# A change to a kernel

A Trainium2 kernel in raw Bass. Each change is traced through the code before it is run; then its result is given, and at the end why.

## The inputs

The reference program's inputs, by name, type and shape:

~~~text
x: float32 [2, 1024, 256]
cond_1024: float32 [2, 256]
L0_cond_weight: float32 [1, 256, 256, 1]
L0_ffn_weight: float32 [256, 256]
L0_ffn_aux_weight1: float32 [256, 256]
L0_ffn_aux_weight2: float32 [256, 256]
L0_ffn_bias: float32 [256]
L1_cond_Wq1: float32 [256, 256]
L1_cond_bq1: float32 [256]
L1_cond_Wq2: float32 [256, 256]
L1_cond_bq2: float32 [256]
L1_cond_Wk1: float32 [256, 256]
L1_cond_bk1: float32 [256]
L1_cond_Wk2: float32 [256, 256]
L1_cond_bk2: float32 [256]
L1_cond_Wv: float32 [512, 256]
L1_cond_bv: float32 [256]
L1_cond_alpha: float32 []
L1_ffn_clip_x: float32 [1]
L1_ffn_clip_down: float32 [1]
L1_ffn_w_gate: float32 [704, 256]
L1_ffn_w_up: float32 [704, 256]
L1_ffn_w_down: float32 [256, 704]
~~~

## The kernel

This version passes the check below. Parts that the changes do not touch are left out, as marked.

~~~python
import math
from contextlib import ExitStack
import concourse.bass as bass
from concourse import mybir
P = 128
B, L, D, I = 2, 1024, 256, 704
DC = D // P
NQ = L // D
TOK = B * L
NT = TOK // P
TPB = L // P
HALF = 512
NH = TOK // HALF
NG = NH
IF = I // P
IREST = I - IF * P
IC = IF + 1
QMAX = 127.0
MAGIC = 1.5 * 2.0 ** 23
MIX_SCALE = 1.0 / math.sqrt(D)
ATT_SCALE = 1.0 / math.sqrt(D)
# ... lines 22 to 28 left out
assert 2 * IREST == P and DC == 2 and B == 2
# ... lines 30 to 45 left out
def build_block(nc, x, cond, mix_w, l0_w, l0_a1, l0_a2, l0_bias, wq1, bq1, wq2, bq2, wk1, bk1, wk2, bk2,
                wv, bv, alpha, clip_x, clip_down, w_gate, w_up, w_down, out):
    extra, misc_order = misc_schedule()
    misc_at = {item: n for n, item in enumerate(misc_order)}
    def misc_reads(item):
        return sum(i[0] not in ("query", "value", "rank") for i in misc_order[:misc_at[item] + 1])
# ... lines 52 to 59 stand in the diff
    def sums(u):
        return 3 if u == 0 else 2 * (u + 1)
    pieces = [(0, 0, "dve", "pool"), (0, 1, "act", "act"), (0, 2, "dve", "pool"), (0, 3, "dve", "pool"),
              (0, 4, "act", "act"), (0, IF, "dve", "dve"),
              (1, 0, "dve", "pool"), (1, 1, "act", "act"), (1, 2, "dve", "pool"), (1, 3, "dve", "pool"),
# ... lines 65 to 78 left out
    with ExitStack() as ctx:
        def sb(name, shape, dt, scope=ctx):
            return scope.enter_context(nc.sbuf_tensor(name, shape, dt))
        def sem(name):
            return ctx.enter_context(nc.semaphore(name))
        ident = sb("ident", [P, P], F32)
        identb = sb("identb", [P, P], BF16)
        ones = sb("ones", [P, P], F32)
        rows = sb("rows", [16, P], F32)
        cols = sb("cols", [P, 16], F32)
        C_COND, C_BIAS, C_BQ1, C_BK1, C_BQ2, C_BK2, C_BV = 0, 4, 6, 8, 10, 12, 14
# ... lines 90 to 93 left out
        wvh = sb("wvh", [P, DC, VW], F32R)
        wvl = sb("wvl", [P, DC, VW], F32R)
        gh = sb("gh", [P, DC, D], F32R)
        gl = sb("gl", [P, DC, D], F32R)
        gateT = sb("gateT", [P, DC, I], BF16)
# ... lines 99 to 105 stand in the diff
        wmax = sb("wmax", [P, 14], F32)
        wsc = sb("wsc", [P, 14], F32)
        winv = sb("winv", [P, 14], F32)
        gus = sb("gus", [P, 12], F32)
        spread = sb("spread", [P, P], F32)
        x1T = sb("x1T", [P, NH, DC, HALF], F32)
        with ExitStack() as scope:
            xn = sb("xn", [P, B, DC, NQ * D], F32, scope)
        with ExitStack() as scope:
            yst = sb("yst", [P, NH, DC, HALF], F32, scope)
        prob = sb("prob", [P, 2, L], F32)
        pth = sb("pth", [P, 2, TPB, P], F32R)
        with ExitStack() as scope:
            cth = sb("cth", [P, 2, DC, HALF], F32R, scope)
            ctl = sb("ctl", [P, 2, DC, HALF], F32R, scope)
# ... lines 121 to 127 stand in the diff
            wq2s = sb("wq2s", [P, DC, D], F32, scope)
            wk2s = sb("wk2s", [P, DC, D], F32, scope)
            wq1s = sb("wq1s", [P, DC, D], F32, scope)
            wk1s = sb("wk1s", [P, DC, D], F32, scope)
        wfT = x1T[:, NH - 1, :, D:2 * D]
        wa1T = a1
        wqT, wkT = wf, wl
# ... lines 135 to 142 left out
        with ExitStack() as scope:
            xh = sb("xh", [P, B, DC, NQ * D], F32R, scope)
            xl = sb("xl", [P, B, DC, NQ * D], F32R, scope)
            x1h = sb("x1h", [P, B, DC, L], F32R, scope)
            x1l = sb("x1l", [P, B, DC, L], F32R, scope)
            vh = sb("vh", [P, NT, D], F32R, scope)
            vl = sb("vl", [P, NT, D], F32R, scope)
            with ExitStack() as inner:
                wTh = sb("wTh", [P, B, DC, D], F32R, inner)
                wTl = sb("wTl", [P, B, DC, D], F32R, inner)
# ... lines 153 to 167 left out
        ps = ctx.enter_context(nc.psum_tensor("ps", [P, 8, HALF], F32))
        MISC = 7
        own_bank = {("out", NT - 1): 6, ("down", 0): 4, ("down", 1): 5, ("up", 1): 7}
        def attended(j):
            return ps[:, 6, (j % 2) * D:(j % 2 + 1) * D] if j < NT - 1 else ps[:, 3, 0:D]
        def probT_bank(j, a):
            return a + (4 if j < NT - 1 else 0)
        EARLY_V = 12
        AMAX_BANK, HMAX_BANK, WSC_BANK, WARM_BANK = 1, 5, 6, 7
# ... lines 177 to 183 stand in the diff
                        ("rl", 2), ("am", 1), ("sx", 1), ("ix", 1), ("hm", 1), ("hs", 1),
                        ("ih", 1), ("dsc", 2), ("junk", 1)):
            cs[name] = (at, n)
            at += n
        assert at <= 160
        def col(name, i=0, n=1):
            a = cs[name][0] + i
            return small[:, a:a + n]
        def flat(t):
            return t.rearrange("p a b -> p (a b)")
        ld_rows, ld_scal, ld_y, ld_mix = sem("ld_rows"), sem("ld_scal"), sem("ld_y"), sem("ld_mix")
        ld_x0 = [[sem(f"ld_x0{h}{c}") for c in range(DC)] for h in range(2)]
        ld_x1 = [sem(f"ld_x1{c}") for c in range(DC)]
        ld_a1, ld_a2, ld_wf = sem("ld_a1"), sem("ld_a2"), sem("ld_wf")
# ... lines 198 to 206 stand in the diff
        m_ps, mh_ready, ml_ready = sem("m_ps"), sem("mh_ready"), sem("ml_ready")
        qkT_ps, wqT_ready, wkT_ready, g_ps = sem("qkT_ps"), sem("wqT_ready"), sem("wkT_ready"), sem("g_ps")
        gh_ready, gl_ready = sem("gh_ready"), sem("gl_ready")
        vec_ps, vec_ready, a1dot_ps = sem("vec_ps"), sem("vec_ready"), sem("a1dot_ps")
        za_ready, ea_ready = sem("za_ready"), sem("ea_ready")
# ... lines 212 to 240 left out
        def blocks(bank):
            return ps[:, bank, :].rearrange("p (c n) -> p c n", c=DC)
        def square(w):
            return w.rearrange("(c p) n -> p c n", p=P)
        def x_rows(b, c):
            return x[b].rearrange("(c p q) f -> c p (q f)", p=P, q=NQ)[c]
        def half(n):
            return slice((n % 2) * HALF, (n % 2 + 1) * HALF)
# ... lines 249 to 257 left out
        def multiplied(u):
            pool_has_it = u in POOL_UNITS
            return hid_pool if pool_has_it else hid_dve, units_upto(u, pool_has_it) + (not pool_has_it)
        block = ctx.enter_context(nc.Block())
# ... lines 262 to 269 stand in the diff
            for c in range(DC):
                sp.dma_start(xn[:, 0, c, half(1)], x_rows(0, c)[:, half(1)]).then_inc(ld_x0[1][c], 16)
            sp.dma_start(wq2s[:], square(wq2)).then_inc(ld_qk, 16)
            sp.dma_start(wk2s[:], square(wk2)).then_inc(ld_qk, 16)
            for c in range(DC):
                sp.dma_start(xn[:, 1, c, :], x_rows(1, c)).then_inc(ld_x1[c], 16)
            sp.dma_start(wq1s[:], square(wq1)).then_inc(ld_q1, 16)
            sp.dma_start(wk1s[:], square(wk1)).then_inc(ld_q1, 16)
            sp.dma_start(wvf[:], wv.rearrange("(c p) n -> p c n", p=P)).then_inc(ld_v, 16)
            sp.wait_ge(g_ps, 1)
            sp.wait_ge(vec_ps, 1)
            for w, wn in ((w_gate, wgn), (w_up, wun)):
                sp.dma_start(wn[:, 0:IF, :], w[0:IF * P, :].rearrange("(c p) n -> p c n", p=P)).then_inc(ld_ffn, 16)
                for side in range(2):
                    sp.dma_start(wn[side * IREST:(side + 1) * IREST, IF, :], w[IF * P:I, :]).then_inc(ld_ffn, 16)
            sp.dma_start(wdn[:], w_down.rearrange("(c p) n -> p c n", p=P)).then_inc(ld_ffn, 16)
            for n in range(NH):
                b, q0 = n // 2, 2 * (n % 2)
                for oc in range(DC):
                    if n < ROWS:
                        sp.wait_ge(y_ready, n * DC + oc + 1)
                    else:
                        sp.wait_ge(added[add_on(n, oc)], added_upto(n, oc))
                    sp.dma_start(out[b].rearrange("(c p q) f -> c p (q f)", p=P, q=NQ)[oc][:, q0 * D:(q0 + 2) * D],
                                 yst[:, n, oc, :]).then_inc(stored, 16)
# ... lines 295 to 310 stand in the diff
                for c in range(DC):
                    act.wait_ge(ld_x0[h][c], 16)
                    copy(xh[:, 0, c, half(h)], xn[:, 0, c, half(h)], xh_ready)
            def x1_hi(c):
                act.wait_ge(ld_x1[c], 16)
# ... lines 316 to 324 stand in the diff
                for c in range(DC):
                    act.wait_ge(h_ps, n * DC + c + 1)
                    act.activation(x1T[:, n, c, :], ps[:, 2 + c, :], ACT.Tanh,
                                   bias=cols[:, C_BIAS + c:C_BIAS + c + 1]).then_inc(tanh_ready, 1)
                for c in range(DC):
# ... lines 330 to 351 stand in the diff
            copy(wqT[:], blocks(6), wqT_ready)
            layer0_out(0)
# ... lines 354 to 366 stand in the diff
            def query_hi(g, c, src):
                act.activation(xh[:, g // 2, c, half(g)], src, ACT.Identity, bias=col("ucol", c)).then_inc(qh_ready, 1)
            layer0_out(2)
            for c in range(DC):
                act.wait_ge(q0_ps, c + 1)
                query_hi(0, c, ps[:, c, :])
            layer0_out(3)
            def value_hi(v, bank):
                copy(vh[:, v, :], ps[:, bank, 0:D], vh_ready)
            def softmax(j):
# ... lines 377 to 381 left out
                act.activation(prob[:, j % 2, :], ps[:, 2 * (j % 2):2 * (j % 2) + 2, :], ACT.Exp,
                               bias=col("nb", j % 2), scale=ATT_SCALE,
                               accum_out=col("ls", j % 4)).then_inc(p_ready, 1)
            def probT_hi(j):
                for a in range(2):
# ... lines 387 to 389 left out
                    copy(pth[:, j % 2, a * 4:(a + 1) * 4, :], ps[:, probT_bank(j, a), :], pth_ready)
            def out_hi(j):
                act.wait_ge(misc_ps, misc_at[("out", j)] + 1)
                act.wait_ge(rcol_ready, DC)
                for c in range(DC):
                    ins = act.activation(outT[:, c, j * P:(j + 1) * P], ps[:, own_bank.get(("out", j), MISC), c * P:(c + 1) * P], ACT.Identity,
                                         bias=col("rcol", c * B + j // TPB))
                ins.then_inc(misc_used, 1)
            def extra_read(item):
# ... lines 399 to 403 left out
                else:
                    src = ps[:, own_bank.get(item, MISC), :].bitcast(BF16)
                    kind, c = item
                    if kind == "down":
                        act.activation(downT[:, :, c * P:(c + 1) * P],
                                       src[:, 0:IC * P].rearrange("p (i n) -> p i n", i=IC),
                                       ACT.Copy).then_inc(misc_used, 1)
                    else:
                        act.activation((gateT if kind == "gate" else upT)[:, c, :], src[:, 0:I],
                                       ACT.Copy).then_inc(misc_used, 1)
# ... lines 414 to 432 left out
            act.activation(col("junk"), ones[:, 0:1], ACT.Silu)
# ... lines 434 to 439 left out
            act.activation(x_piece(xi, 0, 1), x_piece(outT, 0, 1), ACT.Copy, scale=col("ix")).then_inc(xi_act, 1)
            act.wait_ge(xi_act, 1)
            copy(x_piece(xq, 0, 1), x_piece(xi, 0, 1), xq_act)
            act.wait_ge(xi_dve, 2)
            copy(x_piece(xq, 1, 0), x_piece(xi, 1, 0), xq_act)
            act.wait_ge(scales_ready, 1)
            def silu(u, s=slice(0, L)):
                act.activation(sil[:, u % 4, s], flat(ps[:, 4 * (u % 2):4 * (u % 2) + 2, :])[:, s], ACT.Silu,
                               scale=gus[:, units[u][0]:units[u][0] + 1]).then_inc(sil_ready, 1)
            def up_copy(u):
# ... lines 450 to 453 left out
                act.activation(upc[:, m % 2, :], flat(ps[:, 4 * (u % 2) + 2:4 * (u % 2) + 4, :]), ACT.Copy,
                               scale=gus[:, up_row:up_row + 1]).then_inc(upc_ready, 1)
# ... lines 456 to 467 left out
            def rows_out(n, ocs=range(DC)):
                for oc in ocs:
                    act.wait_ge(y_ps, n * DC + oc + 1)
                    copy(yst[:, n, oc, :], ps[:, 4 + 2 * (n % 2) + oc, :], y_ready)
            for m in range((NH - ROWS) * DC):
                act.wait_ge(x1b_ps, m + 1)
                copy(yst[:, ROWS + m // DC, m % DC, :], ps[:, (0, 1, 4)[m % 3], :], x1n_ready)
            act.wait_ge(wbc_ps, 1)
            for k in range(2):
                copy(wbc[:, k, :], ps[:, WSC_BANK, 0:D], wbc_ready)
            act.wait_ge(ih_ready, 1)
            for q in pieces:
                if q[:2] == (NH - 1, 0):
                    rows_out(0)
                if q[2] == "act":
                    act.activation(piece_of(hi8, hir, q), piece_of(hid, hidr, q), ACT.Copy,
                                   scale=col("ih")).then_inc(rounded["act"], 1)
                if q[3] == "act":
                    act.wait_ge(rounded[q[2]], rounded_upto(q, q[2]))
                    copy(piece_of(hq, hqr, q), piece_of(hi8, hir, q), hq_ready["act"])
            rows_out(1)
        @block.vector
        def _(dve):
            steps = [0]
            def link(ins):
                steps[0] += 1
                ins.then_inc(dve_step, 1)
                dve.wait_ge(dve_step, steps[0])
# ... lines 496 to 513 stand in the diff
            link(dve.tensor_tensor(col("t0", 0, 4), col("r0", 0, 4), col("r0", 0, 4), ALU.mult))
            link(dve.tensor_tensor(col("t0", 0, 4), col("t0", 0, 4), col("s2", 0, 4), ALU.mult))
            link(dve.tensor_scalar(col("t0", 0, 4), col("t0", 0, 4), -0.5 * MIX_SCALE, 1.5 * MIX_SCALE, ALU.mult,
# ... lines 517 to 532 stand in the diff
                for c in range(DC):
                    dve.wait_ge(xT_ps, n * DC + c + 1)
                    dve.wait_ge(tanh_ready, n * DC + c + 1)
                    t = x1T[:, n, c, :]
# ... lines 537 to 552 stand in the diff
                link(dve.tensor_scalar(col("q1", 2 * c, 2), ps[:, 7, 4 + 2 * c:6 + 2 * c],
                                       cols[:, C_BQ1 + c:C_BQ1 + c + 1], None, ALU.add))
            for c in range(DC):
                dve.scalar_tensor_tensor(out=col("prod", 2 * c, 2), in0=ps[:, 7, 8 + 2 * c:10 + 2 * c],
                                         scalar=cols[:, C_BK1 + c:C_BK1 + c + 1], in1=col("q1", 2 * c, 2),
# ... lines 558 to 571 stand in the diff
            mixed_lo(3)
            dve.wait_ge(wv_ready, 4)
            for c in range(DC):
                low(wvl[:, c, 0:D], wvf[:, DC + c, :], wvh[:, c, 0:D], wv_ready)
                dve.scalar_tensor_tensor(out=wvl[:, c, D:VW], in0=ones[:, 0:2], scalar=col("wbcol", c),
                                         in1=wvh[:, c, D:VW].bitcast(F32), op0=ALU.mult,
                                         op1=ALU.subtract).then_inc(wv_ready, 1)
            def broadcast_softmax():
                dve.wait_ge(ea_ready, B)
# ... lines 581 to 590 left out
            def rank_one_vectors():
                xs = col("xs", 0, 8).rearrange("p (b h c) -> p b h c", b=B, h=2)
                link(dve.tensor_tensor(col("xsum", 0, 4).rearrange("p (b c) -> p b c", b=B), xs[:, :, 0, :],
                                       xs[:, :, 1, :], ALU.add))
                for b in range(B):
                    into = [col(v, 0, 4).rearrange("p (c b) -> p c b", b=B)[:, :, b] for v in ("vx", "vc")]
                    dve.tensor_scalar(into[0], col("xsum", b * DC, DC), col("nap", b), None,
                                      ALU.mult).then_inc(vxc_ready, 1)
                    dve.tensor_scalar(into[1], cols[:, C_COND + b * DC:C_COND + (b + 1) * DC], col("coef", b), None,
                                      ALU.mult).then_inc(vxc_ready, 1)
            def query_lo(g, c, src):
                dve.wait_ge(qh_ready, g * DC + c + 1)
                dve.scalar_tensor_tensor(out=xl[:, g // 2, c, half(g)], in0=src, scalar=col("ucol", c),
                                         in1=xh[:, g // 2, c, half(g)].bitcast(F32), op0=ALU.add,
                                         op1=ALU.subtract).then_inc(ql_ready, 1)
            layer0_add(2)
# ... lines 607 to 609 left out
            layer0_add(3)
            def value_lo(v, bank):
                dve.wait_ge(vh_ready, v + 1)
                dve.tensor_scalar(tcol[:, v:v + 1], ps[:, bank, D:D + 1], col("bb0"), None, ALU.add)
                low(vl[:, v, :], ps[:, bank, 0:D], vh[:, v, :], vl_ready)
            def row_max(j):
# ... lines 616 to 618 left out
                link(dve.tensor_reduce(col("mx", j % 2), flat(ps[:, 2 * (j % 2):2 * (j % 2) + 2, :]), X_AXIS, ALU.max))
                link(dve.tensor_tensor(col("m2", j % 2), col("mx", j % 2), tcol[:, j:j + 1], ALU.add))
                dve.tensor_scalar(col("nb", j % 2), col("m2", j % 2), tcol[:, j:j + 1], -ATT_SCALE, ALU.subtract,
                                  ALU.mult).then_inc(nb_ready, 1)
            def probT_lo(j):
                for a in range(2):
                    dve.wait_ge(pth_ready, 2 * j + a + 1)
                    low(flat(ptl[:, j % 2, a * 4:(a + 1) * 4, :]), ps[:, probT_bank(j, a), :],
                        flat(pth[:, j % 2, a * 4:(a + 1) * 4, :]), ptl_ready)
            def attention_out(j):
# ... lines 629 to 633 left out
                dve.tensor_scalar(on_s[:, j % 2, :], attended(j), col("rl", j % 2), None,
                                  ALU.mult).then_inc(o_ready, 1)
            def out_max(j):
                dve.wait_ge(misc_used, misc_reads(("out", j)))
                dve.tensor_reduce(amax[:, j:j + 1], outT[:, :, j * P:(j + 1) * P], mybir.AxisListType.XY, ALU.max,
                                  apply_absolute_value=True).then_inc(am_ready, 1)
            def ffn_weight_scales(k, part):
                dve.wait_ge(ld_ffn, 16 * 7)
                wn, at_col, n = ((wgn, 0, IC // 2), (wun, IC, IC // 2), (wdn, 2 * IC, DC // 2))[k]
                s = slice(at_col + part * n, at_col + (part + 1) * n)
# ... lines 644 to 655 left out
            for c in range(DC):
                dve.scalar_tensor_tensor(out=col("rcol", c * B, B), in0=col("coef", 0, 2),
                                         scalar=cols[:, C_BV + c:C_BV + c + 1],
# ... lines 659 to 692 left out
            link(dve.tensor_scalar(spread[:], ps[:, AMAX_BANK, 0:P], col("sg127", 0), None, ALU.mult, ALU.max,
                                   accum_out=col("sx")))
            dve.reciprocal(col("ix"), col("sx")).then_inc(ix_ready, 1)
            dve.wait_ge(ix_ready, 1)
            def x_round(n, c):
                dve.tensor_scalar(x_piece(xi, n, c), x_piece(outT, n, c), col("ix"), None,
# ... lines 699 to 709 left out
            def multiply(u, s=slice(0, L)):
                i, k = units[u][0], u % 2
                dve.scalar_tensor_tensor(out=hidden(u)[:, s], in0=flat(ps[:, 4 * k + 2:4 * k + 4, :])[:, s],
# ... lines 713 to 741 left out
            link(dve.tensor_scalar(spread[:], ps[:, HMAX_BANK, 0:P], col("sg127", 1), None, ALU.mult, ALU.max,
                                   accum_out=col("hs")))
# ... lines 744 to 780 left out
        def _(pool):
            pool.memset(ident[:], 0.0).then_inc(zeroed, 1)
            pool.wait_ge(zeroed, 1)
            pool.affine_select(out=ident[:], in_=ident[:], compare_op=ALU.not_equal, fill=1.0, base=0,
                               pattern=[[-1, P]], channel_multiplier=1).then_inc(ident_ready, 1)
            pool.wait_ge(ident_ready, 1)
            pool.tensor_copy(identb[:], ident[:]).then_inc(ident_ready, 1)
            vectors = [(0, cond.rearrange("b (c p) -> (b c) p", p=P))]
            vectors += [(at_row, v.rearrange("(c p) -> c p", p=P)) for at_row, v in
                        ((C_BIAS, l0_bias), (C_BQ1, bq1), (C_BK1, bk1), (C_BQ2, bq2), (C_BK2, bk2), (C_BV, bv))]
            def x_lo(b, c, s, part):
                pool.wait_ge(xh_ready, part)
                pool.tensor_tensor(xl[:, b, c, s], xn[:, b, c, s], xh[:, b, c, s].bitcast(F32),
                                   ALU.subtract).then_inc(xl_pool, 1)
            for at_row, v in vectors:
                pool.dma_start(rows[at_row:at_row + v.shape[0], :], v).then_inc(ld_rows, 16)
# ... lines 797 to 804 left out
            def x1_lo(n):
                for c in range(DC):
                    pool.wait_ge(x1h_ready, n * DC + c + 1)
                    pool.tensor_tensor(x1l[:, n // 2, c, half(n)], x1T[:, n, c, :],
                                       x1h[:, n // 2, c, half(n)].bitcast(F32), ALU.subtract).then_inc(x1l_ready, 1)
            x_lo(0, 0, half(0), 1)
            for c in range(DC):
                x_lo(0, c, half(1), DC + c + 1)
# ... lines 813 to 850 left out
        def _(pe):
            def square_T(bank, w):
                for i in range(DC):
                    for o in range(DC):
                        last = pe.transpose(ps[:, bank, i * D + o * P:i * D + (o + 1) * P], w[:, o, i * P:(i + 1) * P],
                                            ident[:])
                return last
            def square_mm(bank, aT, b):
                for m in range(DC):
                    for k in range(DC):
                        last = pe.matmul(ps[:, bank, m * D:(m + 1) * D], aT[:, k, m * P:(m + 1) * P], b[:, k, :],
                                         start=(k == 0), stop=(k == DC - 1))
                return last
            def keep_warm(bank, n):
                for _ in range(n):
                    pe.matmul(ps[:, bank, :], identb[:], gateT[:, 0, 0:HALF], start=True, stop=True)
            def three_passes(dst, operands, before=None):
                passes = [p for ah, al, bh, bl in operands for p in ((ah, bh), (ah, bl), (al, bh))]
                for n, (a, b) in enumerate(passes):
                    if before:
# ... lines 871 to 879 stand in the diff
                for c in range(DC):
                    if n >= 1:
                        pe.wait_ge(ctl_ready, (n - 1) * DC + c + 1)
                    for k in range(2):
                        f0 = (q0 + k) * D + c * P
                        last = three_passes(ps[:, c, k * D:(k + 1) * D],
# ... lines 886 to 891 stand in the diff
                    if n == 0:
                        for o in range(DC):
                            pe.wait_ge(ld_x0[0][o], 16)
                    else:
                        pe.wait_ge(x1T_ready, (n - 1) * DC + c + 1)
                    for k in range(2):
                        for o in range(DC):
                            f0 = (q0 + k) * D + c * P
                            last = pe.transpose(ps[:, 4 + c, k * D + o * P:k * D + (o + 1) * P],
                                                xn[:, b, o, f0:f0 + P], ident[:])
                    last.then_inc(xT_ps, 1)
            def project(n):
                pe.wait_ge(ctl_ready, DC * (n + 1))
                if n == 0:
                    pe.wait_ge(ml_ready, 1)
                for c in range(DC):
                    if n >= 1:
                        pe.wait_ge(tanh_ready, (n - 1) * DC + c + 1)
                    three_passes(ps[:, 2 + c, :], [(mh[:, k, c * P:(c + 1) * P], ml[:, k, c * P:(c + 1) * P],
# ... lines 911 to 966 stand in the diff
            def query(g, c, bank):
                b = g // 2
                pe.wait_ge(x1l_ready, DC * (g + 1))
                return three_passes(ps[:, bank, :], [(gh[:, k, c * P:(c + 1) * P], gl[:, k, c * P:(c + 1) * P],
                                                      x1h[:, b, k, half(g)], x1l[:, b, k, half(g)])
# ... lines 972 to 976 left out
            x_T(3)
            project(3)
# ... lines 979 to 984 left out
            def scores(j):
# ... lines 986 to 993 left out
                for a in range(2):
                    s = slice(a * HALF, (a + 1) * HALF)
                    last = three_passes(ps[:, 2 * (j % 2) + a, :],
                                        [(xh[:, b, k, t], xl[:, b, k, t], x1h[:, b, k, s], x1l[:, b, k, s])
                                         for k in range(DC)])
                last.then_inc(s_ps, 1)
            def prob_T(j):
                pe.wait_ge(p_ready, j + 1)
                for a in range(2):
# ... lines 1003 to 1006 left out
                    for k in range(4):
                        last = pe.transpose(ps[:, probT_bank(j, a), k * P:(k + 1) * P],
                                            prob[:, j % 2, (4 * a + k) * P:(4 * a + k + 1) * P], ident[:])
                    last.then_inc(t_ps, 1)
# ... lines 1011 to 1036 left out
            def out_T(j):
# ... lines 1038 to 1040 left out
                for c in range(DC):
                    last = pe.transpose(ps[:, own_bank.get(("out", j), MISC), c * P:(c + 1) * P], on_s[:, j % 2, c * P:(c + 1) * P], ident[:])
                last.then_inc(misc_ps, 1)
            def ffn_weight_T(kind, c):
# ... lines 1045 to 1047 left out
                for i in range(IC):
                    if k < 2:
                        m = P if i < IF else IREST
                        last = pe.transpose(dst[:, i * P:i * P + m], w8[k][0:m, i * D + c * P:i * D + (c + 1) * P],
                                            identb[0:m, 0:m])
                    elif i < IF:
                        last = pe.transpose(dst[:, i * P:(i + 1) * P], w8[k][:, c * I + i * P:c * I + (i + 1) * P],
                                            identb[:])
                    else:
                        pe.transpose(dst[:, i * P:(i + 1) * P], w8[k][:, (c + 1) * I - P:(c + 1) * I], identb[:])
                        last = pe.transpose(dst[0:IREST, i * P:(i + 1) * P], w8[k][:, (c + 1) * I - IREST:(c + 1) * I],
                                            identb[:])
                return last
            def do_extra(item):
                if own_bank.get(item, MISC) == MISC:
                    misc_turn(item)
                if item[0] == "query":
                    last = query(item[1], item[2], MISC)
                elif item[0] == "value":
                    last = value(item[1], MISC)
                elif item[0] == "rank":
                    last = rank_columns()
                else:
                    last = ffn_weight_T(*item)
                last.then_inc(misc_ps, 1)
# ... lines 1073 to 1083 left out
            def rank_columns():
                pe.wait_ge(vxc_ready, 2 * B)
                for m in range(DC):
                    for k in range(DC):
                        for n, (w, v) in enumerate(((wvf[:, DC + k, :], "vx"), (wvf[:, k, :], "vc"))):
                            last = pe.matmul(ps[:, MISC, 2 * m:2 * m + 2], w[:, m * P:(m + 1) * P], col(v, k * B, B),
                                             start=(k == 0 and n == 0), stop=(k == DC - 1 and n == 1))
                return last
# ... lines 1092 to 1113 left out
            def ffn_half(u, g, a):
                i, t0 = units[u]
                k = u % 2
                for side in range(1 if i < IF else 2):
                    lo, m = (0, P) if i < IF else (side * IREST, IREST)
                    t = t0 + side * L + a * HALF
# ... lines 1120 to 1126 left out
                    for c in range(DC):
                        last = pe.matmul(ps[lo:lo + m, 4 * k + 2 * g + a, :], (gateT, upT)[g][:, c, i * P:i * P + m],
                                         xq[:, c, t:t + HALF], start=(c == 0), stop=(c == DC - 1))
                return last.then_inc(up_ps if g else gate_ps, 1)
            def up_read(u):
                return (upc_ready, units_upto(u, True)) if u in POOL_UNITS else multiplied(u)
            def spread_max(column, bank):
                return pe.transpose(ps[:, bank, 0:P], column.broadcast_to([P, P]), ident[:])
# ... lines 1135 to 1155 left out
            for m in range((NH - ROWS) * DC):
# ... lines 1157 to 1159 left out
                for k in range(2):
                    for c in range(DC):
                        s = k * D + oc * P
                        last = pe.transpose(ps[:, (0, 1, 4)[m % 3], k * D + c * P:k * D + (c + 1) * P],
                                            x1T[:, n, c, s:s + P], ident[:])
                last.then_inc(x1b_ps, 1)
            pe.wait_ge(upc_ready, len(POOL_UNITS))
            for c in range(DC):
                last = pe.transpose(ps[:, WSC_BANK, c * P:(c + 1) * P],
                                    wsc[:, 12 + c:13 + c].broadcast_to([P, P]), ident[:])
            last.then_inc(wbc_ps, 1)
# ... lines 1171 to 1174 left out
            def down(n):
# ... lines 1176 to 1179 left out
                def product(i, c):
# ... lines 1181 to 1185 left out
                    return pe.matmul(dst, downT[side, IF, c * P:(c + 1) * P], hqr[side, half(n)], start=False,
# ... lines 1187 to 1191 left out
                def rows(i, oc):
                    for k in range(2):
# ... lines 1194 to 1198 left out
                        else:
                            side, t = slice(b * IREST, (b + 1) * IREST), n % 2 * HALF + at
                            last = pe.matmul(dst, hqr[side, t:t + P], downT[side, IF, :], start=False, stop=(k == 1))
                    if i == IF:
                        last.then_inc(rows_ps, 1)
                for i in range(IC):
                    piece_ready(i)
                    for c in range(DC):
                        if i == 0 and n >= 2:
                            pe.wait_ge(yT_ready, (n - 2) * DC + c + 1)
                        (product if n < ROWS else rows)(i, c)
            def rows_back(n):
# ... lines 1211 to 1213 left out
                for oc in range(DC):
                    for k in range(2):
                        for c in range(DC):
                            s = k * D + oc * P
                            last = pe.transpose(ps[:, 4 + 2 * (n % 2) + oc, k * D + c * P:k * D + (c + 1) * P],
                                                x1T[:, n, c, s:s + P], ident[:])
                    last.then_inc(y_ps, 1)
# ... lines 1221 to 1230 left out
def kernel(**inputs):
# ... lines 1232 to 1242 left out
    args.append(nc.dram_tensor("result", (B, L, D), F32, kind="ExternalOutput").ap())
# ... lines 1244 to 1246 left out
~~~

## The check

Each version is built for the chip and then run in the instruction-level simulator with its race detector on. The run must end, and the outputs must be finite and agree with the reference within bounds. A version can fail by a data race, a semaphore race, a deadlock, NaN or inf, wrong values, a read of memory that it has not written, or a refusal by the build. The simulator fills memory that was never written with NaN and refuses most reads of bytes that still belong to an earlier tile.

## Change 1, to the kernel above

~~~diff
--- before.py
+++ after.py
@@ -52,8 +52,7 @@
     units = [(i, tp * L) for tp in range(B) for i in range(IF)] + [(IF, 0)]
     NU = len(units)
     POOL_UNITS = [1, 3, 5, 7, 9]
-    WARM0 = 34
-    WARM1 = 8
+    WARM0, WARM1, WARM2 = 9, 4, 5
     AHEAD = 1
     def units_upto(u, on_pool):
         return sum((v in POOL_UNITS) == on_pool for v in range(u + 1))
@@ -99,7 +98,7 @@
         upT = sb("upT", [P, DC, I], BF16)
         downT = sb("downT", [P, IC, D], BF16)
         on_s = sb("on_s", [P, 2, D], F32)
-        ybc = on_s
+        yrows = on_s[0:B * DC, 0, 0:P]
         tcol = sb("tcol", [P, NT], F32)
         amax = sb("amax", [P, NT], F32)
         hmax = sb("hmax", [P, NU], F32)
@@ -121,7 +120,8 @@
         outT = sb("outT", [P, DC, TOK], F32)
         with ExitStack() as scope:
             wl = sb("wl", [P, DC, D], F32, scope)
-            wmix = sb("wmix", [P, B, DC, D], F32, scope)
+            diag = sb("diag", [P, B, DC, P], F32, scope)
+            wsq = sb("wsq", [P, DC, D], F32, scope)
             wf = sb("wf", [P, DC, D], F32, scope)
             a1 = sb("a1", [P, DC, D], F32, scope)
             a2 = sb("a2", [P, DC, D], F32, scope)
@@ -177,7 +177,7 @@
         wbc = on_s
         cs = {}
         at = 0
-        for name, n in (("ss", 4), ("s2", 4), ("rt", 4), ("r0", 4), ("t0", 4), ("dn", 4), ("ucol", 2), ("wbcol", 2),
+        for name, n in (("ycol", 4), ("y2", 4), ("s2", 4), ("rt", 4), ("r0", 4), ("t0", 4), ("dn", 4), ("ucol", 2), ("wbcol", 2),
                         ("q1", 4), ("prod", 4), ("bb", 2), ("bb0", 1), ("za", 2), ("zn", 2), ("ea", 2), ("se", 2),
                         ("re", 2), ("nap", 2), ("coef", 2), ("xs", 8), ("xsum", 4), ("vx", 4), ("vc", 4),
                         ("rcol", 4), ("ew", 2), ("sg", 2), ("sg127", 2), ("mx", 2), ("m2", 2), ("nb", 2), ("ls", 4),
@@ -198,9 +198,10 @@
         ld_qk, ld_v, ld_q1, ld_ffn = sem("ld_qk"), sem("ld_v"), sem("ld_q1"), sem("ld_ffn")
         zeroed, ident_ready, ones_ready = sem("zeroed"), sem("ident_ready"), sem("ones_ready")
         rowsT_ps, cols_ready = sem("rowsT_ps"), sem("cols_ready")
-        v_ready, ss_ready, s2_ready, rt_ready = (sem("v_ready"), sem("ss_ready"), sem("s2_ready"),
-                                                 sem("rt_ready"))
-        dn_ready, w_dve, w_act = sem("dn_ready"), sem("w_dve"), sem("w_act")
+        yT_raw_ps, ycol_ready, y2_ready = sem("yT_raw_ps"), sem("ycol_ready"), sem("y2_ready")
+        wl_ps, wsq_ready, ss_ps = sem("wl_ps"), sem("wsq_ready"), sem("ss_ps")
+        s2_ready, rt_ready = sem("s2_ready"), sem("rt_ready")
+        dn_ready, diag_ready = sem("dn_ready"), sem("diag_ready")
         wT_ps, wTh_ready, wTl_ready = sem("wT_ps"), sem("wTh_ready"), sem("wTl_ready")
         xh_ready, xl_dve, xl_pool = sem("xh_ready"), sem("xl_dve"), sem("xl_pool")
         wfT_ps, wfT_ready, wa1T_ps, wa1T_ready = sem("wfT_ps"), sem("wfT_ready"), sem("wa1T_ps"), sem("wa1T_ready")
@@ -262,8 +263,7 @@
         @block.sync
         def _(sp):
             sp.dma_start(wl[:], mix_w.rearrange("a (c p) n z -> p (a c) (n z)", p=P)).then_inc(ld_mix, 16)
-            for c in range(DC):
-                sp.dma_start(xn[:, 0, c, half(0)], x_rows(0, c)[:, half(0)]).then_inc(ld_x0[0][c], 16)
+            sp.dma_start(xn[:, 0, 1, half(0)], x_rows(0, 1)[:, half(0)]).then_inc(ld_x0[0][1], 16)
             sp.dma_start(wf[:], square(l0_w)).then_inc(ld_wf, 16)
             sp.dma_start(a1[:], square(l0_a1)).then_inc(ld_a1, 16)
             sp.dma_start(a2[:], square(l0_a2)).then_inc(ld_a2, 16)
@@ -295,16 +295,15 @@
             sp.wait_ge(stored, 16 * NH * DC)
         @block.scalar
         def _(act):
-            act.dma_start(ybc[:], cond.partition_broadcast(P)).then_inc(ld_y, 16)
+            act.dma_start(yrows, cond.rearrange("b (c p) -> (b c) p", p=P)).then_inc(ld_y, 16)
+            act.dma_start(xn[:, 0, 0, half(0)], x_rows(0, 0)[:, half(0)]).then_inc(ld_x0[0][0], 16)
             act.wait_ge(ones_ready, 1)
             act.activation(col("junk"), ones[:, 0:1], ACT.Sqrt)
             def copy(dst, src, ready):
                 act.activation(dst, src, ACT.Copy).then_inc(ready, 1)
             def row_norms():
-                for k in range(0, B * DC, 2):
-                    act.wait_ge(v_ready, k + 1)
-                    act.activation(outT[:, 0, k * D:(k + 1) * D], wmix[:, k // DC, k % DC, :], ACT.Square,
-                                   accum_out=col("ss", k)).then_inc(ss_ready, 1)
+                act.wait_ge(wl_ps, 1)
+                act.activation(flat(wsq[:]), ps[:, 6, :], ACT.Square).then_inc(wsq_ready, 1)
                 act.wait_ge(s2_ready, 1)
                 act.activation(col("rt", 0, 4), col("s2", 0, 4), ACT.Sqrt).then_inc(rt_ready, 1)
             def x0_hi(h):
@@ -316,9 +315,12 @@
                 copy(xh[:, 1, c, :], xn[:, 1, c, :], xh_ready)
             def mixT_hi(b):
                 act.wait_ge(wT_ps, b + 1)
-                copy(wTh[:, b], ps[:, 6 + b, :], wTh_ready)
-            def mixed_hi(n):
-                for c in range(DC):
+                act.wait_ge(ycol_ready, 1)
+                for i in range(DC):
+                    act.activation(wTh[:, b, i, :], blocks(6 + b)[:, i, :], ACT.Copy,
+                                   scale=col("ycol", b * DC + i)).then_inc(wTh_ready, 1)
+            def mixed_hi(n, cs=range(DC)):
+                for c in cs:
                     act.wait_ge(ct_ps, n * DC + c + 1)
                     copy(cth[:, n % 2, c, :], ps[:, c, :], cth_ready)
             def layer0_out(n):
@@ -330,22 +332,20 @@
                     act.wait_ge(x1T_ready, n * DC + c + 1)
                     copy(x1h[:, n // 2, c, half(n)], x1T[:, n, c, :], x1h_ready)
             row_norms()
-            act.wait_ge(wfT_ps, 1)
-            copy(wfT, blocks(7), wfT_ready)
             x0_hi(0)
-            act.wait_ge(dn_ready, 1)
-            for c in range(DC):
-                act.activation(wmix[:, 1, c, :], wmix[:, 1, c, :], ACT.Copy, scale=col("dn", DC + c)).then_inc(w_act, 1)
             mixT_hi(0)
             mixT_hi(1)
+            act.wait_ge(wfT_ps, 1)
+            copy(wfT, blocks(3), wfT_ready)
+            x0_hi(1)
+            mixed_hi(0)
             act.wait_ge(wa1T_ps, 1)
             copy(wa1T[:], blocks(2), wa1T_ready)
-            x0_hi(1)
-            mixed_hi(0)
+            act.activation(col("junk"), ones[:, 0:1], ACT.Tanh)
+            mixed_hi(1, [0])
             act.wait_ge(m_ps, 1)
             copy(mh[:], blocks(3), mh_ready)
-            act.activation(col("junk"), ones[:, 0:1], ACT.Tanh)
-            mixed_hi(1)
+            mixed_hi(1, [1])
             for c in range(DC):
                 x1_hi(c)
             act.wait_ge(qkT_ps, 1)
@@ -354,13 +354,13 @@
             act.wait_ge(g_ps, 1)
             copy(gh[:], ps[:, 6, :], gh_ready)
             mixed_hi(2)
+            layer0_out(1)
+            mixed_hi(3)
             act.wait_ge(za_ready, 3)
             for b in range(B):
                 act.activation(col("ea", b), col("za", b), ACT.Exp, bias=col("zn", b)).then_inc(ea_ready, 1)
             act.wait_ge(ld_scal, 48)
             act.activation(col("ew", 0, 2), scal[:, 1:3], ACT.Exp, scale=-1.0).then_inc(sige_ready, 1)
-            layer0_out(1)
-            mixed_hi(3)
             act.wait_ge(wv_ready, 2)
             for c in range(DC):
                 copy(wvh[:, c, 0:D], wvf[:, DC + c, :], wv_ready)
@@ -496,18 +496,12 @@
             def low(dst, src, hi, ready):
                 dve.tensor_tensor(dst, src, hi.bitcast(F32), ALU.subtract).then_inc(ready, 1)
             dve.memset(ones[:], 1.0).then_inc(ones_ready, 1)
-            dve.wait_ge(ld_y, 16)
-            dve.wait_ge(ld_mix, 16)
-            for k in range(B * DC):
-                dve.tensor_tensor(wmix[:, k // DC, k % DC, :], wl[:, k % DC, :], ybc[:, k // DC, :],
-                                  ALU.mult).then_inc(v_ready, 1)
-            for k in range(1, B * DC, 2):
-                dve.wait_ge(v_ready, B * DC)
-                w = wmix[:, k // DC, k % DC, :]
-                dve.scalar_tensor_tensor(out=outT[:, 0, k * D:(k + 1) * D], in0=w, scalar=1.0, in1=w, op0=ALU.mult,
-                                         op1=ALU.mult, accum_out=col("ss", k)).then_inc(ss_ready, 1)
-            dve.wait_ge(ss_ready, B * DC)
-            dve.tensor_scalar(col("s2", 0, 4), col("ss", 0, 4), MIX_SCALE * MIX_SCALE, 1e-8, ALU.mult,
+            dve.wait_ge(yT_raw_ps, 1)
+            dve.tensor_copy(col("ycol", 0, 4), ps[:, 3, 0:4]).then_inc(ycol_ready, 1)
+            dve.wait_ge(ycol_ready, 1)
+            dve.tensor_tensor(col("y2", 0, 4), col("ycol", 0, 4), col("ycol", 0, 4), ALU.mult).then_inc(y2_ready, 1)
+            dve.wait_ge(ss_ps, 1)
+            dve.tensor_scalar(col("s2", 0, 4), ps[:, 2, 0:4], MIX_SCALE * MIX_SCALE, 1e-8, ALU.mult,
                               ALU.add).then_inc(s2_ready, 1)
             dve.wait_ge(rt_ready, 1)
             link(dve.reciprocal(col("r0", 0, 4), col("rt", 0, 4)))
@@ -517,16 +511,26 @@
                                    ALU.add))
             dve.tensor_tensor(col("dn", 0, 4), col("r0", 0, 4), col("t0", 0, 4), ALU.mult).then_inc(dn_ready, 1)
             dve.wait_ge(dn_ready, 1)
-            for c in range(DC):
-                w = wmix[:, 0, c, :]
-                dve.tensor_scalar(w, w, col("dn", c), None, ALU.mult).then_inc(w_dve, 1)
+            def row_scales(b):
+                for o in range(DC):
+                    dve.tensor_scalar(diag[:, b, o, :], ident[:], col("dn", o * B + b), None,
+                                      ALU.mult).then_inc(diag_ready, 1)
+            row_scales(0)
+            row_scales(1)
             dve.wait_ge(xh_ready, 2)
             low(xl[:, 0, 1, half(0)], xn[:, 0, 1, half(0)], xh[:, 0, 1, half(0)], xl_dve)
-            for b in range(B):
-                dve.wait_ge(wTh_ready, b + 1)
-                low(flat(wTl[:, b]), ps[:, 6 + b, :], flat(wTh[:, b]), wTl_ready)
-            def mixed_lo(n):
-                for c in range(DC):
+            def mixT_lo(b):
+                for i in range(DC):
+                    dve.wait_ge(wTh_ready, b * DC + i + 1)
+                    dve.scalar_tensor_tensor(out=wTl[:, b, i, :], in0=blocks(6 + b)[:, i, :],
+                                             scalar=col("ycol", b * DC + i), in1=wTh[:, b, i, :].bitcast(F32),
+                                             op0=ALU.mult, op1=ALU.subtract).then_inc(wTl_ready, 1)
+            mixT_lo(0)
+            dve.wait_ge(rowsT_ps, 1)
+            dve.tensor_copy(cols[:], ps[:, 2, 0:16]).then_inc(cols_ready, 1)
+            mixT_lo(1)
+            def mixed_lo(n, cs=range(DC)):
+                for c in cs:
                     dve.wait_ge(cth_ready, n * DC + c + 1)
                     low(ctl[:, n % 2, c, :], ps[:, c, :], cth[:, n % 2, c, :], ctl_ready)
             def layer0_add(n):
@@ -537,16 +541,16 @@
                     dve.scalar_tensor_tensor(out=t, in0=ps[:, 4 + c, :], scalar=1.0, in1=t, op0=ALU.mult,
                                              op1=ALU.add, accum_out=col("xs", n * DC + c)).then_inc(x1T_ready, 1)
             mixed_lo(0)
+            mixed_lo(1, [0])
             dve.wait_ge(mh_ready, 1)
             low(flat(ml[:]), ps[:, 3, :], flat(mh[:]), ml_ready)
-            mixed_lo(1)
-            dve.wait_ge(rowsT_ps, 1)
-            dve.tensor_copy(cols[:], ps[:, 6, 0:16]).then_inc(cols_ready, 1)
+            mixed_lo(1, [1])
             dve.wait_ge(qkT_ps, 2)
             dve.tensor_copy(flat(wkT[:]), ps[:, 7, :]).then_inc(wkT_ready, 1)
             layer0_add(0)
             dve.wait_ge(gh_ready, 1)
             low(flat(gl[:]), ps[:, 6, :], flat(gh[:]), gl_ready)
+            mixed_lo(2)
             dve.wait_ge(vec_ps, 1)
             dve.tensor_copy(col("ucol", 0, 4), ps[:, 7, 0:4]).then_inc(vec_ready, 1)
             for c in range(DC):
@@ -558,14 +562,13 @@
                                          op0=ALU.add, op1=ALU.mult).then_inc(vec_ready, 1)
             dve.tensor_tensor(col("bb", 0, 2), cols[:, C_BQ2:C_BQ2 + 2], cols[:, C_BK2:C_BK2 + 2],
                               ALU.mult).then_inc(vec_ready, 1)
-            mixed_lo(2)
+            layer0_add(1)
             dve.wait_ge(a1dot_ps, 1)
             dve.tensor_scalar(col("za", 0, 2), ps[:, 7, 16:18], ATT_SCALE, None, ALU.mult).then_inc(za_ready, 1)
             dve.tensor_scalar(col("zn", 0, 2), ps[:, 7, 16:18], -ATT_SCALE, None, ALU.mult).then_inc(za_ready, 1)
             dve.tensor_copy(col("bb", 0, 2), ps[:, 7, 18:20]).then_inc(za_ready, 1)
             dve.wait_ge(za_ready, 3)
             link(dve.tensor_tensor(col("bb0"), col("bb", 0), col("bb", 1), ALU.add))
-            layer0_add(1)
             dve.wait_ge(ld_v, 16)
             for c in range(DC):
                 dve.tensor_scalar(wvh[:, c, D:VW], ones[:, 0:2], col("wbcol", c), None, ALU.mult).then_inc(wv_ready, 1)
@@ -871,9 +874,9 @@
                         before(n)
                     last = pe.matmul(dst, a, b, start=(n == 0), stop=(n == len(passes) - 1))
                 return last
-            def mix(n):
+            def mix(n, behind=None):
                 b, q0 = n // 2, 2 * (n % 2)
-                pe.wait_ge(wTl_ready, b + 1)
+                pe.wait_ge(wTl_ready, DC * (b + 1))
                 if n == 0:
                     pe.wait_ge(xl_dve, 1)
                 pe.wait_ge(xl_pool, (1, 3, 5, 5)[n])
@@ -886,6 +889,8 @@
                                             [(xh[:, b, i, f0:f0 + P], xl[:, b, i, f0:f0 + P], wTh[:, b, i, :],
                                               wTl[:, b, i, :]) for i in range(DC)])
                     last.then_inc(ct_ps, 1)
+                    if behind and c in behind:
+                        behind[c]()
             def x_T(n):
                 b, q0 = n // 2, 2 * (n % 2)
                 for c in range(DC):
@@ -911,56 +916,79 @@
                                                     cth[:, n % 2, k, :], ctl[:, n % 2, k, :])
                                                    for k in range(DC)]).then_inc(h_ps, 1)
             pe.wait_ge(ident_ready, 1)
-            for _ in range(WARM0):
-                pe.transpose(ps[:, 0, 0:P], ident[:], ident[:])
+            def warm(n):
+                for _ in range(n):
+                    pe.transpose(ps[:, 0, 0:P], ident[:], ident[:])
+            warm(WARM0)
+            pe.wait_ge(ld_y, 16)
+            pe.transpose(ps[:, 3, 0:B * DC], yrows, ident[0:B * DC, 0:B * DC]).then_inc(yT_raw_ps, 1)
+            pe.wait_ge(ld_mix, 16)
+            square_T(6, wl).then_inc(wl_ps, 1)
+            warm(WARM1)
+            pe.wait_ge(wsq_ready, 1)
+            pe.wait_ge(y2_ready, 1)
+            for o in range(DC):
+                for k in range(DC):
+                    last = pe.matmul(ps[:, 2, o * B:(o + 1) * B], wsq[:, k, o * P:(o + 1) * P],
+                                     col("y2", 0, 4)[:, k:k + DC + 1:DC], start=(k == 0), stop=(k == DC - 1))
+            last.then_inc(ss_ps, 1)
+            warm(WARM2)
             x_T(0)
+            def scaled_T(b):
+                pe.wait_ge(diag_ready, DC * (b + 1))
+                for i in range(DC):
+                    for o in range(DC):
+                        last = pe.matmul(ps[:, 6 + b, i * D + o * P:i * D + (o + 1) * P], wl[:, o, i * P:(i + 1) * P],
+                                         diag[:, b, o, :], start=True, stop=True)
+                last.then_inc(wT_ps, 1)
+            scaled_T(0)
+            scaled_T(1)
             pe.wait_ge(ld_wf, 16)
-            square_T(7, wf).then_inc(wfT_ps, 1)
-            for _ in range(WARM1):
-                pe.transpose(ps[:, 0, 0:P], ident[:], ident[:])
+            pe.wait_ge(ycol_ready, 1)
+            square_T(3, wf).then_inc(wfT_ps, 1)
+            pe.wait_ge(ld_rows, 16 * 7)
+            pe.wait_ge(s2_ready, 1)
+            pe.transpose(ps[:, 2, 0:16], rows[:], ident[0:16, 0:16]).then_inc(rowsT_ps, 1)
+            mix(0)
             pe.wait_ge(ld_a1, 16)
             pe.wait_ge(wfT_ready, 1)
+            pe.wait_ge(cols_ready, 1)
             square_mm(2, a1, wfT).then_inc(wa1T_ps, 1)
-            pe.wait_ge(w_dve, DC)
-            square_T(6, wmix[:, 0]).then_inc(wT_ps, 1)
-            pe.wait_ge(w_act, DC)
-            square_T(7, wmix[:, 1]).then_inc(wT_ps, 1)
-            mix(0)
-            pe.wait_ge(wa1T_ready, 1)
-            pe.wait_ge(ld_a2, 16)
-            square_mm(3, wa1T, a2).then_inc(m_ps, 1)
-            mix(1)
-            pe.wait_ge(ld_rows, 16 * 7)
-            pe.transpose(ps[:, 6, 0:16], rows[:], ident[0:16, 0:16]).then_inc(rowsT_ps, 1)
+            def first_layer_weights():
+                pe.wait_ge(wa1T_ready, 1)
+                pe.wait_ge(ld_a2, 16)
+                square_mm(3, wa1T, a2).then_inc(m_ps, 1)
+            mix(1, {0: first_layer_weights})
             pe.wait_ge(ld_qk, 32)
-            pe.wait_ge(cols_ready, 1)
-            pe.wait_ge(wTl_ready, B)
+            pe.wait_ge(wTl_ready, B * DC)
             square_T(6, wq2s).then_inc(qkT_ps, 1)
             square_T(7, wk2s).then_inc(qkT_ps, 1)
-            project(0)
-            pe.wait_ge(wqT_ready, 1)
-            pe.wait_ge(wkT_ready, 1)
-            square_mm(6, wqT, wkT).then_inc(g_ps, 1)
-            pe.wait_ge(ld_q1, 32)
-            for at_col, wT, bias in ((0, wkT, C_BQ2), (2, wqT, C_BK2)):
+            def bias_vector(at_col, wT, bias):
                 for m in range(DC):
                     for k in range(DC):
                         pe.matmul(ps[:, 7, at_col + m:at_col + m + 1], wT[:, k, m * P:(m + 1) * P],
                                   cols[:, bias + k:bias + k + 1], start=(k == 0), stop=(k == DC - 1))
-            for at_col, w in ((4, wq1s), (8, wk1s)):
+            def cond_vectors(at_col, w):
+                pe.wait_ge(ld_q1, 32)
                 for m in range(DC):
                     for k in range(DC):
                         last = pe.matmul(ps[:, 7, at_col + 2 * m:at_col + 2 * m + 2], w[:, k, m * P:(m + 1) * P],
                                          cols[:, C_COND + k:C_COND + k + DC + 1:DC], start=(k == 0),
                                          stop=(k == DC - 1))
-            last.then_inc(vec_ps, 1)
-            mix(2)
+                return last
+            project(0)
+            pe.wait_ge(wqT_ready, 1)
+            pe.wait_ge(wkT_ready, 1)
+            bias_vector(0, wkT, C_BQ2)
+            square_mm(6, wqT, wkT).then_inc(g_ps, 1)
+            bias_vector(2, wqT, C_BK2)
+            mix(2, {0: lambda: cond_vectors(4, wq1s), 1: lambda: cond_vectors(8, wk1s).then_inc(vec_ps, 1)})
+            x_T(1)
+            project(1)
             pe.wait_ge(vec_ready, 4)
             for k in range(DC):
                 pe.matmul(ps[:, 7, 16:18], ones[:], col("prod", 2 * k, 2), start=(k == 0), stop=(k == DC - 1))
             pe.matmul(ps[:, 7, 18:20], ones[:], col("bb", 0, 2), start=True, stop=True).then_inc(a1dot_ps, 1)
-            x_T(1)
-            project(1)
             mix(3)
             x_T(2)
             project(2)
~~~

### Trace

1. The hunks, in order.
   - WARM0, WARM1 and WARM2 become 9, 4 and 5.
   - `ybc` becomes `yrows` = `on_s[0:4, 0, 0:128]`.
   - `wmix` gives way to `diag` and `wsq`.
   - In `small`, `ss` gives way to `ycol` and `y2`.
   - Seven semaphores are replaced by ten.
   - On the queues, x half 0 chunk 0 moves from sync to scalar, and cond is loaded as rows.
   - Scalar: a Square of bank 6, scaled copies into `wTh`, `wfT` from bank 3, and a new order of `mixed_hi` and `layer0_out(1)`.
   - Vector: `ycol`, `y2`, `s2` from bank 2, `diag`, a scaled `wTl`, `cols` from bank 2, and a new order.
   - TensorE: raw transposes, a sum by matmul, `scaled_T`, hooks inside `mix`, and a new order.

2. Space. `wmix` took 2*2*256*4 = 4096 bytes. `diag` takes 2*2*128*4 = 2048 and `wsq` takes 2*256*4 = 2048, so the later buffers keep their offsets. The columns of `small` run 28 (seven names of four), 32, 51, 77, 97, 104, 108. `assert at <= 160` holds. The parameter named `cs` in `mixed_lo` and `mixed_hi` is local to them; `col` still reads the outer `cs`.

3. Are the row norms right? `yrows` row b*2+c is transposed to column b*2+c, 4 rows against `ident[0:4,0:4]`. `square_T(6, wl)` leaves [input, output] blocks, and the Square keeps that layout in `wsq[:, k, o]`. The moving slice `k:k+3:2` gives {0,2} for k=0 and {1,3} for k=1, which is chunk k of both batches. Output column o*B+b gathers both k. `row_scales` reads `col("dn", o * B + b)`, the same layout, so it closes.

4. Are the scaled weights right? `scaled_T` computes `wl[:, o, i-block].T @ diag`, which is w[o,i]*dn[o] at block i, columns o. Scalar multiplies by `col("ycol", b * DC + i)`, one value per input partition. Vector forms the same product and subtracts `wTh`. It has one PSUM input and one SBUF tensor, which is allowed. The product matches weight times cond times demodulation.

5. Who writes each new operand first?
   - `y2` is written after `wait_ge(ycol_ready, 1)`, and TensorE waits `y2_ready` 1.
   - `wsq` is covered by `wsq_ready`.
   - `ident`, read by Vector for `diag`, comes from Pool. Vector has waited `yT_raw_ps`, raised after TensorE waited `ident_ready`.
   - `ycol` on Scalar is covered by `wait_ge(ycol_ready, 1)`.
   - `dn` is covered by `dn_ready`.
   - `cols`, as the Tanh bias, is ordered by `cols_ready`, which TensorE waits before `project(0)` raises `h_ps`.

6. Is any bank overwritten early?
   - Bank 3: the cond transpose is read by Vector. `ycol_ready` is waited before `square_T(3, wf)`, `wfT_ready` before the later product, and `ml_ready` before `project(0)`.
   - Bank 2: the sums are read into `s2`. `s2_ready` precedes the rows transpose, `cols_ready` precedes `square_mm(2, ...)`, and `wa1T_ready` precedes `project`.
   - Bank 6: `wsq_ready` precedes `scaled_T(0)`, and `wTl_ready` 4 precedes `square_T(6, wq2s)`.
   - Bank 7: `wTl_ready` 4 again, then `wkT_ready` before `bias_vector`. `vec_ready` 4 precedes columns 16 to 19; it counts 1 + 2 + 1.
   - Banks 0 and 1: the warm-up only precedes `mix(0)`, and each later chunk waits `ctl_ready`.

7. Can Scalar and Vector meet in one bank? Vector waits `wTh_ready, b * DC + i + 1`. At b=0, i=0 that is 1, so Vector may read bank 6 columns 0:256 while Scalar reads bank 6 columns 256:512. The bytes are disjoint and both accesses are reads, so no data is unordered. The Trainium skill's PSUM page, however, says two engines on one bank and quadrant collide even for two reads. The old code waited for the whole bank. This is a real chip hazard. `attended(j)` alternates halves of bank 6, but the waits of its writer are left out, so it does not tell whether such sharing is already present. Whether the simulator reports read against read is not settled by the printed lines.

8. Counts through the first trips.
   - `wTh_ready` and `wTl_ready` now reach 4. `mix` waits 2 for b=0 and 4 for b=1.
   - `xh_ready` still rises in the order half 0, half 1, batch 1, so Pool's parts 1, 3 and 4 hold.
   - `ld_x0[0][0]` is raised once, by the scalar queue, and its readers wait 16.

9. Does the reordering deadlock?
   - TensorE raises `wT_ps` 2 and `wfT_ps`, then the rows transpose. `mix(0)` needs `wTl_ready` 2, which Vector gives before it waits `rowsT_ps`.
   - Scalar serves `mixed_hi(0)` and then `wa1T_ps`; TensorE issues them in that order.
   - `mix(1)` chunk 0 raises `ct_ps` 3. The hook then waits `wa1T_ready`, which Scalar gave earlier. Scalar takes chunk 0 and then `m_ps`. Vector does `mixed_lo(1,[0])`, `ml`, then chunk 1. All match.
   - `mix(2)` hooks wait `ld_q1`, whose DMAs sit before any sync-queue wait. Vector runs `mixed_lo(2)` before `vec_ps`, which TensorE raises after chunk 1.
   - `project(1)` needs `ctl_ready` 6, given there. Scalar's `layer0_out(1)` waits `x1T_ready` 3 and 4. Vector reaches `layer0_add(1)` with only `vec_ps` between.
   - `mix(3)` raises `ct_ps` 7. Vector arrives at `mixed_lo(3)` after `a1dot_ps`, raised before `mix(3)`. No cycle appears.

10. Is `cth` reused too soon? `mixed_hi(2)` writes slot 0 after `ct_ps` 5, issued after `project(0)`. `mixed_hi(3)` writes slot 1 after `ct_ps` 7, issued after `project(1)`. The tensor engine page states that matmuls complete in program order, so both writes follow the reads.

11. Do the hooks break an accumulation group? A hook runs after the chunk's last matmul and `then_inc(ct_ps, 1)`, so its groups in bank 3 or 7 start with none open there. The vector columns in bank 7 are each finished before the next starts.

12. Are `wl` and the staging buffers freed in time? `wkT` = `wl` is written after `qkT_ps` 2, behind both `scaled_T` calls. The sync queue loads FFN weights after `vec_ps`, now raised after the last cond matmul, which also follows both bias vectors. Uses of `v_ready` or `wmix` in the omitted Pool lines cannot be seen.

13. Weighing. Layouts, counts, bank handovers and queue orders all close. The riskiest new access is Vector's half-bank read of bank 6 beside Scalar's read of the other half. `wait_ge(wTh_ready, b * DC + i + 1)` orders the bytes but not the bank. Two reads of disjoint bytes most likely pass the race detector, so the forecast is a pass, with a bank conflict as the main alternative.

Verdict before the run: it passes the check (chance of passing: 72 in 100).

### Result

The version failed with a data race.

~~~text
PsumBankConflict: PSUM bank conflict (core 0): DVE READ(ps) and the earlier Activation READ(ps) both use PSUM bank 6, partitions 0-31, and nothing orders them: the earlier instruction is Activation instruction #9 and engine DVE is only synchronized with Activation instructions through #8.
Prior Instruction I-109 : ACT Activation out=[dt.float32r@wTh_set+256:[[1024, 128], [1, 256]]] in=[dt.float32@ps_set+3328:[[4096, 128], [1, 256]], 0, dt.float32@small_set+1:[[160, 128], [1, 1]], 0] func=ActivationFunctionType.Copy  update:S[wTh_ready]++1
Current Instruction I-586 : DVE TensorScalarPtr wait:S[wTh_ready]>=1 out=[dt.float32r@wTl_set:[[1024, 128], [1, 256]]] in=[dt.float32@ps_set+3072:[[4096, 128], [1, 256]], dt.float32@small_set:[[160, 128], [1, 1]], dt.float32@wTh_set:[[1024, 128], [1, 256]]] op0=AluOpType.mult reverse0=False op1=AluOpType.subtract reverse1=False apply_transpose=False is_tensor_scalar_addr=False is_scalar_tensor_tensor=True is_tensor_tensor_scan=False negate_second_output=False  update:S[wTl_ready]++1
~~~

## Trying a fix

Step 7 found this fault. Vector I-586 waits `wTh_ready` 1, leaving Activation instruction #9 (I-109, the second copy from bank 6) unordered. Vector must wait for both copies of a batch: 2 for bank 6, 4 for bank 7, where the slip repeats.

~~~diff
--- before.py
+++ after.py
@@ -521,6 +521,6 @@
             low(xl[:, 0, 1, half(0)], xn[:, 0, 1, half(0)], xh[:, 0, 1, half(0)], xl_dve)
             def mixT_lo(b):
+                dve.wait_ge(wTh_ready, DC * (b + 1))
                 for i in range(DC):
-                    dve.wait_ge(wTh_ready, b * DC + i + 1)
                     dve.scalar_tensor_tensor(out=wTl[:, b, i, :], in0=blocks(6 + b)[:, i, :],
                                              scalar=col("ycol", b * DC + i), in1=wTh[:, b, i, :].bitcast(F32),
~~~

Waits of 2 and 4 put all Scalar reads of banks 6 and 7 before Vector's. Scalar raises both counts without needing `wTl_ready`, so no cycle arises, and the increments of `wTl_ready` stay at four. The other shared banks are handed over whole in the printed lines. The remaining risk is a second fault hidden behind the first, perhaps against left-out lines; a pass is more likely. Chance of passing: 85 in 100.

The patched version passed the check.

The run confirms the repair in the simulator; the patched version was not run on a chip. It cures the fault in bank 6, and the same edit orders bank 7, which no run tested alone. It gives up the overlap of Vector's first block with Scalar's second in each batch, while both engines still work in per-block pieces. The printed code shows no further place that needs this repair.

## Why change 1 failed

The deciding rule is in the Trainium skill's PSUM page: two engines on one bank and quadrant collide, reads against reads included. When the reads overlap, a chip raises `PSUM_COLLISION` and mostly returns wrong data, so it would be harmed too. Before the change, one `copy(wTh[:, b], ps[:, 6 + b, :], wTh_ready)` read the whole bank before Vector's wait could pass.

The trace in hindsight. Step 7 found the exact pair and cited the rule that two reads collide. Step 13 then outweighed the finding with "Two reads of disjoint bytes most likely pass the race detector", which nothing printed supports. Its statement that "bank handovers" all close is false: Vector's first read of bank 6 is not ordered against Scalar's second. The result reports this bank conflict between two reads as a data race.

Step 7 stopped at b=0, although `blocks(6 + b)` repeats the pattern in bank 7.

Step 6 traced each bank only from reader to next writer, so its handovers did not cover two readers. Step 9 also miscounted: `pe.wait_ge(ctl_ready, DC * (n + 1))` makes `project(1)` wait for 4, not 6, which does not change its deadlock answer. Comparing the removed whole-bank `copy` with the per-block `wTh_ready`, as step 7 did, shows what protection was lost.

To carry over. When a change splits one engine's whole-bank PSUM read into pieces that each raise the semaphore, check that the second engine's access is ordered against every piece that touches the same bank and quadrant. Overlapping reads by Scalar and Vector of one bank and quadrant conflict even on disjoint columns.
